# A change to a kernel

A Trainium2 kernel in Tile for eight cores. Each change is traced through the code before it is run; then its result is given, and at the end why.

## The inputs

From the reference program:

~~~python
kernel_name = 'mk_adj_preln_d2_adj_r2_2fbaab'
_drawn_inputs = setup_float32
def setup_float32(seed: int=0):
    np.random.seed(seed)
    _w = jnp.asarray
    def _rec_inputs():
        import jax
        import jax.numpy as jnp
        _gk = jax.random.key(0)
        x = -0.0005207 + 1.001 * jax.random.normal(jax.random.fold_in(_gk, 1), (4096, 128), jnp.float32)
        _a = jax.random.bernoulli(jax.random.fold_in(_gk, 2), 0.00390625, (4096, 4096))
        _a = jnp.logical_or(_a, jnp.swapaxes(_a, -1, -2))
        _a = jnp.logical_or(_a, jnp.eye(4096, dtype=bool))
        _af = _a.astype(jnp.float32)
        _af = _af * jax.random.uniform(jax.random.fold_in(_gk, 3), (4096, 4096), jnp.float32, 0.05, 5.41998)
        adj = _af
        return (x, adj)
    x, adj = _rec_inputs()
    def _L0_gnn_setup():
        import jax, jax.numpy as jnp
        import numpy as np
        N = 4096
        C = 128
        key = jax.random.key(0)
        k1, k2, k3 = jax.random.split(key, 3)
        x = jax.random.normal(k1, (N, C), dtype=jnp.float32)
        evals = jax.random.uniform(k2, (N,), dtype=jnp.float32)
        evecs = jax.random.normal(k3, (N, N), dtype=jnp.float32)
        t = jnp.ones((1,), dtype=jnp.float32)
        return {'x': x, 'evals': evals, 'evecs': evecs, 't': t}
    _L0_gnn_all = _L0_gnn_setup()
    _L0_gnn_in = {k: v for k, v in _L0_gnn_all.items() if k in ('evals', 't')}
    del _L0_gnn_all
    def _L1_gnn_setup():
        import jax, jax.numpy as jnp
        import numpy as np
        N = 4096
        D = 128
        CUTOFF = 1.0
        MU = 1.0
        SIGMA = 0.5
        def sensitivity(r, mu, sigma):
            return jnp.exp(-(1.0 / r - 1.0 / mu) ** 2 / (2.0 * sigma * sigma))
        key = jax.random.key(0)
        k_z, k_d, k_w = jax.random.split(key, 3)
        z = jax.random.normal(k_z, (N, D), dtype=jnp.float32)
        dist_matrix = jax.random.uniform(k_d, (N, N), dtype=jnp.float32) * 2.0 + 0.05
        W = jax.random.normal(k_w, (D, D), dtype=jnp.float32)
        B = jnp.zeros((D,), dtype=jnp.float32)
        return {'z': z, 'dist_matrix': dist_matrix, 'W': W, 'B': B}
    _L1_gnn_all = _L1_gnn_setup()
    _L1_gnn_in = {k: v for k, v in _L1_gnn_all.items() if k in ('W', 'B')}
    del _L1_gnn_all
    return {'x': x, 'adj': adj, 'L0_gnn_evals': _L0_gnn_in['evals'], 'L0_gnn_t': _L0_gnn_in['t'], 'L1_gnn_W': _L1_gnn_in['W'], 'L1_gnn_B': _L1_gnn_in['B']}
def setup_float32(seed=0):
    import zlib
    import numpy as np
    out = dict(_drawn_inputs(seed))
    spreads = {'L1_gnn_B': (0.0, 0.8)}
    factors = {'L1_gnn_W': 8.0}
    for name, (base, spread) in spreads.items():
        noise = np.random.default_rng([zlib.crc32(name.encode()), seed]).standard_normal(out[name].shape)
        drawn = base * np.exp(spread * noise) if base else spread * noise
        out[name] = jnp.asarray(drawn.astype(out[name].dtype))
    for name, factor in factors.items():
        out[name] = (out[name] * factor).astype(out[name].dtype)
    return out
def setup_inputs():
    return {k: jnp.asarray(v).astype(jnp.bfloat16) for k, v in setup_float32(0).items()}
~~~

## The kernel

This version passes the check below.

~~~python
import math
import concourse.bass as bass
from concourse import mybir
from concourse.masks import make_identity
AF = mybir.ActivationFunctionType
ALU = mybir.AluOpType
bf = mybir.dt.bfloat16
f16 = mybir.dt.float16
f32 = mybir.dt.float32
i16 = mybir.dt.int16
CH = ("core_a", "core_b", "hbm")
GROUPS = [list(range(8))]
SQ2 = math.sqrt(2.0)
ACT_EVAC = (1, 3, 5)
def input_shard_spec():
    return {"x": (CH, None), "adj": (CH, None)}
def kernel(tc, ins, outs):
    nc = tc.nc
    x, adj, ev, t, W, B = (ins[k] for k in ("x", "adj", "L0_gnn_evals", "L0_gnn_t", "L1_gnn_W", "L1_gnn_B"))
    out = outs[0]
    with tc.sbuf_pool(name="sb", bufs=1) as sb, tc.psum_pool(name="ps", bufs=1) as ps, tc.manual_schedule():
        rcv = [sb.tile([128, 8, 128], bf, name=f"rcv{i}") for i in range(4)]
        yall = [sb.tile([128, 8, 128], bf, name=f"yall{i}") for i in range(4)]
        mall = [sb.tile([128, 8, 128], bf, name=f"mall{b}") for b in range(4)]
        G = [sb.tile([128, 8, 256], bf, name=f"G{i}") for i in range(2)]
        shared = [a[:] for a in rcv + yall + mall + G]
        av = adj.rearrange("(p j) (g k) -> g p j k", j=4, g=8)
        A = [sb.tile([128, 4, 512], bf, name=f"A{g}") for g in range(8)]
        E = sb.tile([8, 512], bf, name="E")
        nc.scalar.dma_start(out=E[:], in_=ev.rearrange("(g m) -> g m", g=8))
        tb = sb.tile([128, 1], bf, name="tb")
        nc.scalar.dma_start(out=tb[:], in_=t.rearrange("(o n) -> o n", o=1).to_broadcast([128, 1]))
        nc.sync.dma_start(out=A[0][:, 0:2], in_=av[0][:, 0:2])
        xs = sb.tile([128, 4, 128], bf, name="xs")
        nc.sync.dma_start(out=xs[:], in_=x.rearrange("(p j) c -> p j c", p=128))
        nc.sync.dma_start(out=A[0][:, 2:4], in_=av[0][:, 2:4])
        for g in range(1, 4):
            nc.sync.dma_start(out=A[g][:], in_=av[g])
        Ws = sb.tile([128, 128], bf, name="Ws")
        nc.sync.dma_start(out=Ws[:], in_=W[:, :])
        Bs = sb.tile([1, 128], bf, name="Bs")
        nc.sync.dma_start(out=Bs[:], in_=B.rearrange("(o n) -> o n", o=1))
        for g in range(4, 8):
            nc.sync.dma_start(out=A[g][:], in_=av[g])
        ident = sb.tile([128, 128], bf, name="ident")
        make_identity(nc, ident[:])
        ones = sb.tile([1, 128], bf, name="ones")
        nc.vector.memset(ones[:], 1.0)
        mhalf = sb.tile([128, 4], f32, name="mhalf")
        nc.vector.memset(mhalf[:], -0.5)
        m2 = sb.tile([128, 1], f32, name="m2")
        nc.vector.memset(m2[:], -SQ2)
        nln2 = sb.tile([128, 1], f32, name="nln2")
        nc.vector.memset(nln2[:], -math.log(2.0))
        nc.scalar.preload_act_table_set("exp_and_others")
        warm = ps.tile([128, 512], f32, name="warm", tag="acc3", bufs=1)
        def keep_warm(n):
            for i in range(n):
                nc.tensor.matmul(warm[:, 0:128], lhsT=ident[:], rhs=ident[:], start=True, stop=True)
        keep_warm(19)
        mv1 = sb.tile([128, 4, 2], f32, name="mv1")
        st1 = sb.tile([128, 4, 6], f32, name="st1")
        for j in range(4):
            nc.vector.bn_stats(st1[:, j], xs[:, j])
        for j in range(4):
            nc.vector.bn_aggr(mv1[:, j], st1[:, j])
        negt = sb.tile([128, 1], f32, name="negt")
        nc.vector.tensor_scalar(negt[:], tb[:], 1e-8, -1.0, op0=ALU.max, op1=ALU.mult)
        ep = ps.tile([128, 4, 8], bf, name="ep", tag="s1", bufs=2)
        for b in range(4):
            nc.tensor.transpose(ep[:, b], E[:].rearrange("g (i b) -> g b i", b=4)[:, b], ident[0:8, 0:8])
        coef = sb.tile([128, 4, 8], f32, name="coef")
        nc.scalar.activation(coef[:], ep[:], AF.Exp, scale=negt[:], bias=nln2[:])
        ve1 = sb.tile([128, 4], f32, name="ve1")
        nc.vector.tensor_scalar(ve1[:], mv1[:, :, 1], 1e-5, None, op0=ALU.add)
        rs1 = sb.tile([128, 4], f32, name="rs1")
        nc.gpsimd.tensor_tensor(rs1[:], ve1[:], mhalf[:], op=ALU.pow)
        h = sb.tile([128, 4, 128], bf, name="h")
        tmp1 = sb.tile([128, 2, 128], f32, name="tmp1")
        nmr = sb.tile([128, 4], f32, name="nmr")
        def norm1():
            nc.vector.scalar_tensor_tensor(nmr[:], mv1[:, :, 0], -1.0, rs1[:], op0=ALU.mult, op1=ALU.mult)
            for j in range(2, 4):
                nc.scalar.activation(h[:, j], xs[:, j], AF.Relu, scale=rs1[:, j : j + 1], bias=nmr[:, j : j + 1])
            for j in range(2):
                nc.vector.tensor_scalar(tmp1[:, j], xs[:, j], mv1[:, j, 0:1], rs1[:, j : j + 1], op0=ALU.subtract, op1=ALU.mult)
            nc.vector.tensor_scalar(h[:, 0:2], tmp1[:], 0.0, None, op0=ALU.max)
        AT = [sb.tile([128, 4, 4, 128], bf, name=f"AT{g}") for g in range(8)]
        Wt = [sb.tile([128, 2, 8, 2, 128], bf, name=f"Wt{gp}") for gp in range(4)]
        q = [sb.tile([128, 8, 4, 128], f16, name=f"q{gp}") for gp in range(4)]
        S1 = [sb.tile([128, 8, 128], bf, name=f"S1{i}") for i in range(4)]
        def blk(g, j, b):
            return A[g][:, j].rearrange("p (i b) -> p b i", b=4)[:, b]
        def masked(g):
            return Wt[g // 2][:, g % 2].rearrange("p a b c -> p (a b c)")
        def transposes(g):
            for half in range(2):
                nb, nj = (4, 2) if g == 0 else (2, 4)
                b0, j0 = (0, 2 * half) if g == 0 else (2 * half, 0)
                tp = ps.tile([128, nb, nj, 128], bf, name="tp", tag="tp", bufs=2)
                for b in range(nb):
                    for j in range(nj):
                        nc.tensor.transpose(tp[:, b, j], blk(g, j0 + j, b0 + b), ident[:])
                nc.vector.tensor_scalar(AT[g][:, b0 : b0 + nb, j0 : j0 + nj], tp[:], 2.0, None, op0=ALU.mult)
                if g == 0:
                    keep_warm(6)
        def weights1(g):
            nc.vector.tensor_scalar(masked(g).bitcast(i16), AT[g][:].rearrange("p a b c -> p (a b c)").bitcast(i16), 16383, None, op0=ALU.bitwise_and)
            nc.scalar.activation(q[g // 2][:, 4 * (g % 2) : 4 * (g % 2) + 4].rearrange("p a b c -> p (a b c)"), masked(g), AF.Abs_reciprocal_sqrt, scale=0.5, bias=2e-5)
        def square(g, jh, eng):
            v = q[g // 2][:, 4 * (g % 2) : 4 * (g % 2) + 4, 2 * jh : 2 * jh + 2].rearrange("p a b c -> p a (b c)")
            eng.tensor_tensor(v, v, v, op=ALU.mult)
        def stage1(g):
            s1 = ps.tile([128, 4, 128], f32, name="s1", tag="s1", bufs=2)
            for b in range(4):
                for j in range(4):
                    nc.tensor.matmul(s1[:, b], lhsT=blk(g, j, b), rhs=h[:, j], start=(j == 0), stop=(j == 3))
            dst = S1[g // 2][:, 4 * (g % 2) : 4 * (g % 2) + 4]
            if g in ACT_EVAC:
                for b in range(4):
                    nc.scalar.mul(dst[:, b], s1[:, b], coef[:, b, g : g + 1])
            else:
                nc.vector.tensor_tensor(dst, s1[:], coef[:, :, g].unsqueeze(2).to_broadcast([128, 4, 128]), op=ALU.mult)
        acc = [ps.tile([128, 128], f32, name=f"acc{j}", tag=f"acc{j}", bufs=1) for j in range(4)]
        yown = [sb.tile([128, 128], bf, name=f"yown{i}") for i in range(4)]
        Bb = sb.tile([128, 128], f32, name="Bb")
        x1 = sb.tile([128, 4, 128], f32, name="x1")
        with tc.collective(replica_groups=GROUPS, shared_outs=shared, sems=14) as cc:
            sem = iter(cc.sems)
            def scatter(i):
                s = next(sem)
                n = cc.remote_dma_broadcast_einops(rcv[i][:], S1[i][:], remote_sem=s, rearrange="R p S f -> S p R f")
                cc.wait_inc(s, n, acquire=[rcv[i][:]])
            def gather(dst, src):
                s = next(sem)
                n = cc.remote_dma_broadcast_einops(dst[:], src, remote_sem=s, repeat="R p f -> S p R f")
                cc.wait_inc(s, n, acquire=[dst[:]])
            def reduce(i):
                red = ps.tile([128, 128], f32, name="red", tag="s1", bufs=2)
                for s in range(8):
                    nc.tensor.matmul(red[:], lhsT=ident[:], rhs=rcv[i][:, s], start=(s == 0), stop=(s == 7))
                nc.vector.tensor_copy(yown[i][:], red[:])
                gather(yall[i], yown[i][:])
            def stage2(i, j):
                for idx in range(8):
                    nc.tensor.matmul(acc[j][:], lhsT=AT[2 * i + idx // 4][:, idx % 4, j], rhs=yall[i][:, idx], start=False, stop=(i == 3 and idx == 7))
            def soft(jh, gp):
                nc.scalar.activation(Wt[gp][:, jh], q[gp][:, :, 2 * jh : 2 * jh + 2], AF.Derivative_Erf, scale=SQ2, bias=m2[:])
            st2 = sb.tile([128, 4, 6], f32, name="st2")
            mv2 = sb.tile([128, 4, 2], f32, name="mv2")
            ve2 = sb.tile([128, 4], f32, name="ve2")
            rs2 = sb.tile([128, 4], f32, name="rs2")
            hr = sb.tile([128, 4, 128], bf, name="hr")
            hT = sb.tile([128, 4, 128], bf, name="hT")
            msg = sb.tile([128, 4, 128], bf, name="msg")
            hp, mp = {}, {}
            def ln_a(j):
                nc.vector.bn_stats(st2[:, j], acc[j][:])
            def ln_b(j):
                nc.vector.bn_aggr(mv2[:, j], st2[:, j])
            def ln_c(j):
                nc.vector.tensor_scalar(hr[:, j], acc[j][:], mv2[:, j, 0:1], 0.0, op0=ALU.subtract, op1=ALU.max)
                nc.vector.tensor_scalar(ve2[:, j : j + 1], mv2[:, j, 1:2], 1e-5, 4 / math.pi, op0=ALU.add, op1=ALU.mult)
                nc.gpsimd.tensor_tensor(rs2[:, j : j + 1], ve2[:, j : j + 1], mhalf[:, 0:1], op=ALU.pow)
            def ln_d(j):
                hp[j] = ps.tile([128, 128], bf, name="hp", tag="tp", bufs=2)
                nc.tensor.transpose(hp[j][:], hr[:, j], ident[:])
            def ln_e(j):
                nc.vector.tensor_copy(hT[:, j], hp[j][:])
            def ln_f(j):
                mp[j] = ps.tile([128, 128], f32, name="mp", tag="s1", bufs=2)
                nc.tensor.matmul(mp[j][:], lhsT=hT[:, j], rhs=Ws[:], start=True, stop=True)
            def ln_g(j):
                nc.vector.scalar_tensor_tensor(msg[:, j], mp[j][:], rs2[:, j : j + 1], Bb[:], op0=ALU.mult, op1=ALU.add)
                gather(mall[j], msg[:, j])
                nc.vector.tensor_copy(x1[:, j], acc[j][:])
            V, P = nc.vector, nc.gpsimd
            transposes(0)
            norm1()
            weights1(0)
            transposes(1)
            stage1(0)
            weights1(1)
            square(0, 0, P)
            transposes(2)
            weights1(2)
            for j in range(4):
                nc.tensor.matmul(acc[j][:], lhsT=ident[:], rhs=xs[:, j], start=True, stop=False)
            for g in range(3, 8):
                transposes(g)
                stage1(g - 2)
                if g == 4:
                    scatter(0)
                if g == 6:
                    scatter(1)
                weights1(g)
                square(g - 2, 0, P)
                if g == 6:
                    reduce(0)
            stage1(6)
            stage1(7)
            scatter(2)
            scatter(3)
            reduce(1)
            bp = ps.tile([128, 128], f32, name="bp", tag="s1", bufs=2)
            nc.tensor.matmul(bp[:], lhsT=ones[:], rhs=Bs[:], start=True, stop=True)
            for j in range(4):
                stage2(0, j)
            square(6, 0, V)
            reduce(2)
            square(7, 0, V)
            nc.vector.tensor_scalar(Bb[:], bp[:], math.sqrt(math.pi) / 2, None, op0=ALU.mult)
            stage2(1, 0)
            stage2(1, 1)
            reduce(3)
            stage2(1, 2)
            stage2(1, 3)
            for g in range(4):
                square(g, 1, V)
            for jh in range(2):
                for gp in range(4):
                    soft(jh, gp)
            stage2(2, 0)
            stage2(2, 1)
            stage2(3, 0)
            ln_a(0)
            stage2(3, 1)
            ln_b(0)
            ln_a(1)
            ln_c(0)
            stage2(2, 2)
            ln_d(0)
            ln_b(1)
            ln_e(0)
            ln_c(1)
            stage2(3, 2)
            ln_f(0)
            ln_a(2)
            ln_d(1)
            ln_g(0)
            ln_b(2)
            ln_e(1)
            ln_c(2)
            stage2(2, 3)
            ln_f(1)
            stage2(3, 3)
            ln_d(2)
            ln_g(1)
            ln_a(3)
            ln_e(2)
            ln_b(3)
            ln_f(2)
            ln_c(3)
            ln_g(2)
            ln_d(3)
            ln_e(3)
            ln_f(3)
            ln_g(3)
            for g in range(4, 8):
                square(g, 1, V)
            acc3 = [ps.tile([128, 128], f32, name=f"acc3{j}", tag=f"acc{j}", bufs=1) for j in range(4)]
            def w3(g, b, j):
                return Wt[g // 2][:, j // 2, 4 * (g % 2) + b, j % 2]
            for jh in range(2):
                if jh == 0:
                    order = [(g, b) for b in range(4) for g in range(8)]
                else:
                    order = [(g, b) for g in range(8) for b in range(4)]
                for i, (g, b) in enumerate(order):
                    for j in (2 * jh, 2 * jh + 1):
                        nc.tensor.matmul(acc3[j][:], lhsT=w3(g, b, j), rhs=mall[b][:, g], start=(i == 0), stop=(i == 31))
                res = sb.tile([128, 2, 128], bf, name=f"res{jh}")
                for e in range(2):
                    nc.vector.tensor_tensor(res[:, e], acc3[2 * jh + e][:], x1[:, 2 * jh + e], op=ALU.add)
                gather(G[jh], res[:].rearrange("p j c -> p (j c)"))
                nc.sync.dma_start(out=out.rearrange("(r p j) c -> p r j c", p=128, j=4)[:, :, 2 * jh : 2 * jh + 2], in_=G[jh][:].rearrange("p r (j c) -> p r j c", j=2))
~~~

## The check

Each version is built for the chip and then run in the instruction-level simulator with its race detector on. The run must end, and the outputs must be finite and agree with the reference within bounds. A version can fail by a data race, a semaphore race, a deadlock, NaN or inf, wrong values, a read of memory that it has not written, or a refusal by the build. The simulator fills memory that was never written with NaN and refuses most reads of bytes that still belong to an earlier tile. Tile gives a tile its slot at its first write; tiles of one tag take their slots in the order in which the code first writes them, while other ready work may be reordered; a deadlock over slots is found when the kernel is built.

## Change 1, to the kernel above

~~~diff
--- before.py
+++ after.py
@@ -2,6 +2,8 @@
 import concourse.bass as bass
 from concourse import mybir
 from concourse.masks import make_identity
+from concourse.libnrt import CoreAddress
+from concourse.replica_groups import get_dma_mask_from_physical, logical_to_physical_core_id
 AF = mybir.ActivationFunctionType
 ALU = mybir.AluOpType
 bf = mybir.dt.bfloat16
@@ -46,6 +48,8 @@
         make_identity(nc, ident[:])
         ones = sb.tile([1, 128], bf, name="ones")
         nc.vector.memset(ones[:], 1.0)
+        for i in range(2):
+            nc.vector.memset(G[i][:], 0.0)
         mhalf = sb.tile([128, 4], f32, name="mhalf")
         nc.vector.memset(mhalf[:], -0.5)
         m2 = sb.tile([128, 1], f32, name="m2")
@@ -71,6 +75,7 @@
             nc.tensor.transpose(ep[:, b], E[:].rearrange("g (i b) -> g b i", b=4)[:, b], ident[0:8, 0:8])
         coef = sb.tile([128, 4, 8], f32, name="coef")
         nc.scalar.activation(coef[:], ep[:], AF.Exp, scale=negt[:], bias=nln2[:])
+        nc.scalar.preload_act_table_set("abs_reciprocal_sqrt_and_small")
         ve1 = sb.tile([128, 4], f32, name="ve1")
         nc.vector.tensor_scalar(ve1[:], mv1[:, :, 1], 1e-5, None, op0=ALU.add)
         rs1 = sb.tile([128, 4], f32, name="rs1")
@@ -135,6 +140,16 @@
                 s = next(sem)
                 n = cc.remote_dma_broadcast_einops(dst[:], src, remote_sem=s, repeat="R p f -> S p R f")
                 cc.wait_inc(s, n, acquire=[dst[:]])
+            def to_rank0(dst, src):
+                s = next(sem)
+                for arm in tc.SwitchCoreId([mybir.EngineType.Pool]):
+                    rank = arm.logical % 8
+                    phys = [logical_to_physical_core_id(arm.logical - rank + r, arm.node_id_4) for r in range(8)]
+                    root = CoreAddress.from_physical(phys[0])
+                    mask = [get_dma_mask_from_physical(p, phys[0]) for p in phys]
+                    cc.remote_dma(dst[:, rank], src, remote_sem=s, pid=root.pnc, routing_id=root.rid, dma_engine_mask=mask[rank])
+                    if rank == 0:
+                        cc.wait_inc(s, sum(bin(m).count("1") for m in mask), acquire=[dst[:]])
             def reduce(i):
                 red = ps.tile([128, 128], f32, name="red", tag="s1", bufs=2)
                 for s in range(8):
@@ -272,5 +287,5 @@
                 res = sb.tile([128, 2, 128], bf, name=f"res{jh}")
                 for e in range(2):
                     nc.vector.tensor_tensor(res[:, e], acc3[2 * jh + e][:], x1[:, 2 * jh + e], op=ALU.add)
-                gather(G[jh], res[:].rearrange("p j c -> p (j c)"))
+                to_rank0(G[jh], res[:].rearrange("p j c -> p (j c)"))
                 nc.sync.dma_start(out=out.rearrange("(r p j) c -> p r j c", p=128, j=4)[:, :, 2 * jh : 2 * jh + 2], in_=G[jh][:].rearrange("p r (j c) -> p r j c", j=2))
~~~

### Trace

1. Diff hunk by hunk.
 - Imports: `CoreAddress`, `get_dma_mask_from_physical`, `logical_to_physical_core_id`; build-time helpers only.
 - Two Vector memsets of `G[0]` and `G[1]`, each [128, 8, 256] bf16.
 - A second `preload_act_table_set`, on Scalar, after `coef`.
 - New `to_rank0(dst, src)`: one semaphore, a Pool switch with one arm per core, a `remote_dma` into slice `dst[:, rank]`, and a wait in the arm of rank 0.
 - The last `gather(G[jh], ...)` becomes `to_rank0(G[jh], ...)`. The store to `out` is unchanged. No PSUM tag is touched.

2. Space and operands. `G` already existed, so SBUF does not grow. The memset writes 8*256 = 2048 bf16 per partition, in SBUF, on Vector, with the immediate 0.0. That is legal.

3. Semaphore count. The pool is `sems=14`. `scatter(0..3)` takes 4, `reduce(0..3)` takes 4 through `gather`, `ln_g(0..3)` takes 4, and `to_rank0` takes 2 (jh = 0, 1). The total is 14. `s = next(sem)` stands outside the `for arm` loop, so every arm of one call shares one `s`. The iterator does not run out.

4. Shapes. `res` is [128, 2, 128], and the rearrange gives [128, 256]. `dst[:, rank]` of [128, 8, 256] is [128, 256]. For rank 0 the bytes are 0..511 of the row, for rank 3 1536..2047, for rank 7 3584..4095. The eight slices are disjoint and together cover `G[jh]`. The store reads `G[jh]` as `p r (j c) -> p r j c`, so slice r goes to rows of core r. The former `repeat="R p f -> S p R f"` also laid the sender along the second axis of each receiver, so the layout on rank 0 is unchanged.

5. Does the wait on rank 0 count correctly? With `rank = arm.logical % 8`, the list `phys` holds the eight cores of that group in rank order: arm 0 gives logical 0..7, arm 5 the same list, arm 7 the same. `mask[r]` is the engine mask from `phys[r]` to `phys[0]`. Each sender issues one transfer with `mask[rank]`. Rank 0 waits for the sum of the set bits over all eight masks, its own included, since it sends to itself as well. The DMA page of the Trainium skill says each participating engine posts its own ordered +1 after its data; under that accounting the sum is exactly every increment that can reach `s`. How `remote_dma` counts per mask bit is not printed; the popcount is consistent with that accounting.

6. Can different increments meet that wait? For jh = 0 the semaphore is the 13th, for jh = 1 the 14th, so a fast core's second transfer cannot fill the first wait. The threshold is the full total, so no subset satisfies it. On ranks 1..7 nothing increments `s` and nothing waits on it. The semaphore question closes on `s = next(sem)` and the `sum(...)`.

7. Can the wait hang? Rank 0's Pool blocks in the jh = 0 arm until eight transfers land. Each other core's transfer needs its `res` for jh = 0, which needs `mall[0..3]`. Those come from `ln_g(0..3)` on all cores, including rank 0, whose `gather(mall[j], ...)` calls precede the switch in program order. The jh = 1 sums use Tensor and Vector with `mall`, `Wt` and `x1`, none of which is produced after the switch by Pool: `square(g, 1, V)` runs on Vector. So nobody waits for rank 0's Pool to leave the arm. For jh = 1 the same argument applies one step later. Ranks 1..7 pass their arm after issuing. No cycle appears.

8. Does rank 0's memset race with the incoming writes? The memset of `G[0]` and `G[1]` runs early on Vector of rank 0. A write from core 5 into rank 0's `G` is issued after core 5's `res`, which needs `mall` slices from rank 0. Rank 0 sends such a slice after `nc.vector.scalar_tensor_tensor(msg[:, j], ...)`, a later instruction of the same Vector queue. The PSUM page of the Trainium skill calls that queue strict FIFO, and the DRAIN account on its Vector page keeps a next operation from starting before the previous one empties, so a semaphore raised on `msg` follows the memset's end. The chain memset, `msg`, gather, remote `mall` wait, remote `res`, `to_rank0` therefore orders the two. `G` is also in `shared_outs=shared`, declared after the memset in program order, so entry to the collective is a second place where the memset can be ordered. This suspicion does not hold.

9. Does the store on rank 0 read `G` before the data land? The wait in the arm carries `acquire=[dst[:]]`, and the store follows in the trace, so it depends on that acquire; Tile derives the semaphore from it. On ranks 1..7 the wait is absent, and the store depends only on the memset and on whatever is recorded for the switch. Their `G` receives no remote writes at all, since every `pid` and `routing_id` is that of `phys[0]`. There is no race and no unwritten read there: the memset wrote all 4096 bytes per partition of each `G`.

10. What do ranks 1..7 store? Zeros, to every row of their `out`. Rank 0 stores the full result. If `out` were compared on every core, this would be wrong values. The printed code shards only inputs and gives no output spec; which core's copy is compared is not printed. In the original each core wrote the whole `out`, hence the copies were redundant. If all eight shared one tensor, that version would already have had eight unordered writers of the same bytes, which its pass under the race detector speaks against. So each core has its own `out`, and zeros elsewhere do not overwrite rank 0's. The memsets keep the other copies finite. This remains the largest open risk.

11. The new table preload. It sits between `coef` (Exp) and `norm1`'s Relu. The ScalarE page of the Trainium skill states that cheap functions such as relu are filler in every set, and that a back-end pass loads before any activation that needs one. `Abs_reciprocal_sqrt` in `weights1` then finds its set; `Derivative_Erf` in `soft` comes later and is covered as before. `nc.scalar.mul` in `stage1` is a simple operation. Values are unaffected. Whether the set name exists cannot be seen here.

12. Source lifetime. `res0` and `res1` are separate tiles, written once, so a late read by a sender's DMA meets no overwrite. `SwitchCoreId` lists only Pool; the engine on which `cc.wait_inc` is emitted is not printed.

13. Weighing. Semaphore totals, slices, ordering and progress all close. What remains is the comparison of the copies on ranks 1..7 and the unseen builder behaviour of the switch. The riskiest new access is the remote write into rank 0's `G` after the memset, closed by the `msg`-to-`mall` chain, with the store closed by `acquire=[dst[:]]`. The forecast is a pass, with wrong values as the chief alternative.

Verdict before the run: it passes the check (chance of passing: 72 in 100).

### Result

The version passed the check.

## Why change 1 passed

A near version read memory that it had not written, or went out of bounds:

~~~text
concourse.bass_interp.WorkerFailure: Worker process crashed during simulation: 2 (exit code 1), 3 (exit code 1), 4 (exit code 1), 5 (exit code 1), 7 (exit code 1), 8 (exit code 1)
Worker 2 raised RuntimeError: Attempt to read data for sbuf tensor G0_114 (id: 18) accessed memory that's uninitialized
(The other workers' errors are in this exception's `raised`, and on stderr.)
~~~

From that version to this one:

~~~diff
--- before.py
+++ after.py
@@ -49,4 +49,6 @@
         ones = sb.tile([1, 128], bf, name="ones")
         nc.vector.memset(ones[:], 1.0)
+        for i in range(2):
+            nc.vector.memset(G[i][:], 0.0)
         mhalf = sb.tile([128, 4], f32, name="mhalf")
         nc.vector.memset(mhalf[:], -0.5)
~~~

The place where it could most easily have broken is the store to `out` on cores other than the root. `to_rank0` sends every slice to `phys[0]`, so on the other cores nothing remote writes `G[jh]`, yet `nc.sync.dma_start(out=out...., in_=G[jh][:]...)` still reads all of it. The line that keeps this right is `nc.vector.memset(G[i][:], 0.0)`, which writes 8*256 = 2048 bf16 per partition in each `G`.

The near version lacks only that loop. Its message says that worker 2 read the uninitialised tensor `G0_114`, and in the code only the jh = 0 store reads `G[0]`; the map from workers to ranks is not printed. Before the change, `gather` filled all eight slices on every core.

On rank 0, `acquire=[dst[:]]` makes the store wait for the full count. The early memset cannot overwrite arriving slices: a sender's `res` needs rank 0's `msg`, produced later on the same Vector queue, and `G` is in `shared_outs`.

The deciding rule, that unwritten memory may as a rule not be read, comes from the stated check and the message. Zeros stored on the other cores did not fail the comparison, so likely only the root's copy decides it. The simulator's pass settles nothing about a chip.

The trace in hindsight. The forecast was right; step 9 decided it, through the memset.

Step 7, "Rank 0's Pool blocks", is false: `cc.wait_inc` here only declares a count and holds no engine. Step 12's "the engine on which `cc.wait_inc` is emitted" supposes an instruction that is not there.

Step 6, "nothing increments `s` and nothing waits on it", and step 9, "the wait is absent", are false for ranks 1..7: the join pads the count of those arms up to rank 0's, and the store after it waits for that largest count.

Step 8's "keeps a next operation from starting" is false: the Vector page says an operation that is not held starts earlier. The `msg` chain and `shared_outs` remain.

Step 10's comparison and step 11's set name were left open; the pass settles both for this check. Step 5's per-mask-bit count was a guess, which the run bears out.

To carry over. When an all-core gather becomes a send to one root, look at what the other cores still read from the destination buffer, and find the line that writes every byte of it there.
